# A change to a kernel

A Trainium2 kernel in raw Bass. Each change is traced through the code before it is run; then its result is given, and at the end why.

## The inputs

From the reference program:

~~~python
kernel_name = 'mk_seq_preln_d1_jaxref_r4_f01435'
_drawn_inputs = setup_inputs
def setup_inputs(seed: int=0):
    np.random.seed(seed)
    _w = jnp.asarray
    def _L0_attn_setup():
        import jax, jax.numpy as jnp
        import numpy as np
        BLOCK_H = 32
        BLOCK_W = 32
        N_FEAT = 1024
        K_FEAT = 1024
        key = jax.random.key(seed)
        k1, k2, k3 = jax.random.split(key, 3)
        data = jax.random.normal(k1, (4, 256, K_FEAT), dtype=jnp.float32)
        weight = jax.random.normal(k2, (N_FEAT, K_FEAT), dtype=jnp.float32) * 0.02
        nb, kb = (N_FEAT // BLOCK_H, K_FEAT // BLOCK_W)
        block_pattern = jax.random.randint(k3, (nb, kb), 0, 2, dtype=jnp.int32)
        mask = jnp.repeat(jnp.repeat(block_pattern, BLOCK_H, axis=0), BLOCK_W, axis=1)
        return {'data': data, 'weight': weight, 'mask': mask}
    _L0_attn_in = _L0_attn_setup()
    def _L0_ffn_setup():
        import jax, jax.numpy as jnp
        import numpy as np
        TOP_K = 2
        key = jax.random.key(seed)
        k0, k1, k2 = jax.random.split(key, 3)
        B, S, D, H, E = (4, 512, 1024, 1024, 8)
        sc = 1.0 / np.sqrt(D).astype(np.float32)
        x = jax.random.normal(k0, (B, S, D), dtype=jnp.float32)
        W_gate = jax.random.normal(k1, (D, E), dtype=jnp.float32) * sc
        b_gate = jnp.zeros((E,), dtype=jnp.float32)
        W_e = jax.random.normal(k2, (E, D, H), dtype=jnp.float32) * sc
        b_e = jnp.zeros((E, H), dtype=jnp.float32)
        return {'x': x, 'W_gate': W_gate, 'b_gate': b_gate, 'W_e': W_e, 'b_e': b_e}
    _L0_ffn_in = _L0_ffn_setup()
    _d = {'L0_attn_data': _L0_attn_in['data'], 'L0_attn_weight': _L0_attn_in['weight'], 'L0_attn_mask': _L0_attn_in['mask'], 'L0_ffn_W_gate': _L0_ffn_in['W_gate'], 'L0_ffn_b_gate': _L0_ffn_in['b_gate'], 'L0_ffn_W_e': _L0_ffn_in['W_e'], 'L0_ffn_b_e': _L0_ffn_in['b_e']}
    _x0 = _d['L0_attn_data']
    _d['L0_attn_data'] = jax.random.normal(jax.random.fold_in(jax.random.key(seed), 1), (4, 512, 1024), dtype=_x0.dtype)
    del _x0
    return _d
def setup_inputs(seed=0):
    import zlib
    import numpy as np
    out = dict(_drawn_inputs(seed))
    spreads = {'L0_ffn_b_gate': (0.0, 0.1), 'L0_ffn_b_e': (0.0, 0.1)}
    factors = {}
    for name, (base, spread) in spreads.items():
        noise = np.random.default_rng([zlib.crc32(name.encode()), seed]).standard_normal(out[name].shape)
        drawn = base * np.exp(spread * noise) if base else spread * noise
        out[name] = jnp.asarray(drawn.astype(out[name].dtype))
    for name, factor in factors.items():
        out[name] = (out[name] * factor).astype(out[name].dtype)
    return out
~~~

## The kernel

This version passes the check below. Parts that the changes do not touch are left out, as marked.

~~~python
from contextlib import ExitStack
import concourse.bass as bass
from concourse import mybir
F32 = mybir.dt.float32
F32R = mybir.dt.float32r
F16 = mybir.dt.float16
BF16 = mybir.dt.bfloat16
I32 = mybir.dt.int32
U16 = mybir.dt.uint16
ALU = mybir.AluOpType
ACT = mybir.ActivationFunctionType
AX = mybir.AxisListType
P = 128
EPS = 1e-5
TOP_K = 2
HI, LO = 0, 1
PASSES = [(HI, HI), (HI, LO), (LO, HI)]
def build(nc, data, weight, w_gate, b_gate, w_e, b_e, data_t, weight_t, mask_blocks, out):
    N_TOK, D = data.shape
    N_EXP, _, H = w_e.shape
    KT = D // P
    NB = N_TOK // P
    HALF = 512
    NH = H // HALF
    NT = D // P
    SUB = 32
    NSUB = D // SUB
    JB = N_TOK // P
    NC = N_EXP * JB
    N_BLOCKS = (TOP_K * N_TOK + N_EXP * (P - 1)) // P
    EARLY = 2
    TAIL = 24
# ... lines 33 to 35 left out
    N_LATE = N_BLOCKS - EARLY
    LAST = N_BLOCKS - 1
    assert (SNAP + 1) * P * TOP_K >= EARLY * P * N_EXP and SNAP < NB - 3
    assert D == 1024 and H == D and weight.shape == (D, D) and NC == P and N_EXP == 8
    HD = D // 2
    N_QUART = 4
    QUARTER = D // N_QUART
    ctx = ExitStack()
    with ctx:
        x2_rows = nc.dram_tensor("x2_rows", (N_TOK, D), F32, kind="Internal").ap()
        x2_planes = nc.dram_tensor("x2_planes", (N_TOK, 2 * D), U16, kind="Internal").ap()
        cursor = [(nc.sbuf_base + 63) // 64 * 64]
        def at(name, shape, dt, offset):
            return nc.alloc_sbuf_tensor_at(name, shape, dt, offset=offset)
        def sb(name, shape, dt):
            size = 1
            for s in shape[1:]:
                size *= s
            size *= 2 if dt == F16 else 4
            t = at(name, shape, dt, cursor[0])
            cursor[0] += (size + 31) // 32 * 32
            return t
        slot_base = cursor[0]
        slots = sb("slots", [P, 2, 2, KT, H], F32R)
        slot_bytes = 2 * KT * H * 4
        w_stage = at("w_stage", [P, NT, D], F32, slot_base)
        mask_stage = at("mask_stage", [P, NT, D], I32, slot_base + NT * D * 4)
        row_stage = at("row_stage", [P, NT, D], F32, slot_base + NT * D * 4)
        w0_stage = at("w0_stage", [P, KT, H], F32, slot_base + slot_bytes // 2)
        wT = at("wT", [P, 2, KT, D], F32R, slot_base + slot_bytes)
        raw_offset = cursor[0]
        raw = sb("raw", [P, 2, H], F32)
        bias_offset = cursor[0]
        planes = [at("planes_even", [P, 2, D], U16, raw_offset), at("planes_odd", [P, 2, D], U16, bias_offset + H * 4)]
        bias_slot = sb("bias_slot", [P, 2, H], F32)
        xb = sb("xb", [P, 2, D], F32)
        xr_offset = cursor[0]
        xr = sb("xr", [P, 2, D], F32)
        xT = sb("xT", [P, 2, 2, KT, P], F32R)
        x2 = sb("x2", [P, 2, D], F32)
        x2T = sb("x2T", [P, KT, P], F32)
        ident = sb("ident", [P, P], F32)
        group = sb("group", [P, P], BF16)
        tri = sb("tri", [P, P], F16)
        ones16 = sb("ones16", [P, P], F16)
        lane = sb("lane", [P, P], F16)
        own = sb("own", [P, N_EXP], F32)
        first_col = sb("first_col", [P, 1], F32)
        tri_e = sb("tri_e", [P, N_EXP, N_EXP], F32)
        upto = sb("upto", [P, N_EXP], F32)
        eminus = sb("eminus", [P, 2], F32)
        spare = sb("spare", [P, 1], F32)
        half_neg = sb("half_neg", [P, 1], F32)
# ... lines 89 to 102 stand in the diff
        foldedT = sb("foldedT", [P, QUARTER], F32)
        blocks_k = sb("blocks_k", [P, KT, NSUB], BF16)
        blocks_n = sb("blocks_n", [P, KT, P // SUB], F16)
        share4 = sb("share4", [P, FIRST, N_EXP], F32)
        logit4 = sb("logit4", [P, FIRST, N_EXP], F32)
        rank4 = sb("rank4", [P, FIRST, N_EXP], F32)
        chosen4 = sb("chosen4", [P, FIRST, N_EXP], F16)
        chosen_tok4 = sb("chosen_tok4", [P, FIRST, N_EXP], F32)
        pos_i4 = sb("pos_i4", [P, FIRST, N_EXP], I32)
        pos_r4 = sb("pos_r4", [P, FIRST, N_EXP], I32)
        pos_j4 = sb("pos_j4", [P, FIRST, N_EXP], I32)
        assert cursor[0] <= rows_b_offset + D * 4
        cursor[0] = end
# ... lines 116 to 125 left out
        low_bits = sb("low_bits", [P, N_EXP], I32)
        high_bits = sb("high_bits", [P, N_EXP], I32)
        bg = sb("bg", [P, N_EXP], F32)
        st = sb("st", [P, 2, 6], F32)
        mv = sb("mv", [P, 2, 2], F32)
        rs = sb("rs", [P, 2], F32)
        share = sb("share", [P, N_EXP], F32)
        logit = sb("logit", [P, N_EXP], F32)
        gt = sb("gt", [P, N_EXP, N_EXP], F32)
        eq = sb("eq", [P, N_EXP, N_EXP], F32)
        rank = sb("rank", [P, N_EXP], F32)
        chosen = sb("chosen", [P, N_EXP], F16)
        chosen_tok = sb("chosen_tok", [P, 2, N_EXP], F32)
        count = sb("count", [P, N_EXP], F32)
# ... lines 140 to 146 stand in the diff
        rows_a_offset = cursor[0]
        rows_a = sb("rows_a", [P, D], F32)
        eq4 = at("eq4", [P, FIRST, N_EXP, N_EXP], F32, rows_a_offset)
        gt4 = at("gt4", [P, FIRST, N_EXP, N_EXP], F32, rows_a_offset + FIRST * N_EXP * N_EXP * 4)
        count_max = sb("count_max", [P, 1], F32)
        is_max = sb("is_max", [P, N_EXP], F32)
        best = sb("best", [P, 1], F32)
        first = sb("first", [P, N_EXP], F32)
        first_no = sb("first_no", [P, 1], F32)
        others = sb("others", [P, N_EXP], F32)
        expert_at = sb("expert_at", [P, N_EXP], I32)
# ... lines 158 to 160 left out
        order_row = sb("order_row", [P, N_EXP, JB], F16)
        order_col = sb("order_col", [P, 1], F32)
        ahead = sb("ahead", [P, P], F16)
# ... lines 164 to 168 left out
        tok_early = sb("tok_early", [P, EARLY], I32)
        end, cursor[0] = cursor[0], xr_offset
# ... lines 171 to 173 left out
        act_c16 = sb("act_c16", [P, 2], F16)
        queueT = sb("queueT", [P, P], F32)
        pick = sb("pick", [P, N_LATE], F32)
        meta_in = sb("meta_in", [P, N_LATE + N_EXP], F16)
        empty = sb("empty", [P, N_LATE], F32)
        tok_of = sb("tok_of", [P, N_LATE], I32)
        e_of = sb("e_of", [P, N_LATE], I32)
        slot_of = sb("slot_of", [P, N_LATE], I32)
        ready_of = sb("ready_of", [P, N_LATE], I32)
        through = sb("through", [P, N_EXP], I32)
        pace = sb("pace", [P, KT // 2, N_EXP - 1], I32)
# ... lines 185 to 194 stand in the diff
            if t < FIRST:
                return w_stage[:, 2 + t, cols]
            return (xr[:, 0, cols], x2T[:].rearrange("p k t -> p (k t)")[:, cols], xr[:, 1, cols])[t % 3]
        def uses_of(ring, t):
            return len([u for u in range(FIRST, t) if u % 3 == ring])
        def raw_t(t):
            place = {2: 0, 3: 1, 4: 6, 5: 7}.get(t)
            return xb[:, t % 2, :] if place is None else w_stage[:, place, :]
        spread = row_hot[:].rearrange("p e r -> p (e r)").rearrange("p (r q) -> p r q", q=P)
        sum_row = raw[:, 1, :]
# ... lines 205 to 232 left out
        def sem(name):
            return ctx.enter_context(nc.semaphore(name))
        def even_odd(name):
            return [sem(name + "_even"), sem(name + "_odd")]
        s_first, s_const, s_vconst = sem("s_first"), sem("s_const"), sem("s_vconst")
        s_wg, s_bg = sem("s_wg"), sem("s_bg")
        s_spare = sem("s_spare")
        s_w = [sem(f"s_w{r}") for r in range(NT)]
        s_m = [sem(f"s_m{r}") for r in range(NT)]
        l_x, l_raw, l_bias = (even_odd(n) for n in ("l_x", "l_raw", "l_bias"))
        l_x0 = [sem(f"l_x0_{t}") for t in range(FIRST + 2)]
        l_xr0 = [sem(f"l_xr0_{t}") for t in range(FIRST)]
        l_x1f = sem("l_x1f")
        s_r = [sem(f"s_r{r}") for r in range(NT)]
        l_xr, l_x1 = ([sem(f"{n}_{i}") for i in range(3)] for n in ("l_xr", "l_x1"))
        l_w0 = [sem(f"l_w0_{kt}") for kt in range(KT)]
        l_x2, l_add = (even_odd(n) for n in ("l_x2", "l_add"))
        l_gather = [sem(f"l_gather{i}") for i in range(3)]
        l_planes_in = even_odd("l_planes_in")
        c_sum, c_blocks, c_blocks_n, c_wlo = sem("c_sum"), sem("c_blocks"), sem("c_blocks_n"), sem("c_wlo")
        c_spread, c_spread_n, c_repeat = sem("c_spread"), sem("c_spread_n"), sem("c_repeat")
        c_masked, c_whi, c_rows = sem("c_masked"), sem("c_whi"), sem("c_rows")
        c_diag, c_sums, c_srow = sem("c_diag"), sem("c_sums"), sem("c_srow")
        c_cor, c_sown, c_shift = sem("c_cor"), sem("c_sown"), sem("c_shift")
        c_top4, c_place = sem("c_top4"), sem("c_place")
        c_mean1, c_sq1, c_t1, c_xhi, c_xlo = sem("c_mean1"), sem("c_sq1"), sem("c_t1"), sem("c_xhi"), sem("c_xlo")
        c_mm, c_res, c_st2, c_ln2 = sem("c_mm"), sem("c_res"), sem("c_st2"), sem("c_ln2")
        c_rs1, c_rs2 = sem("c_rs1"), sem("c_rs2")
        c_prep, c_part, c_fold, c_gw = sem("c_prep"), sem("c_part"), sem("c_fold"), sem("c_gw")
        c_fold_out, c_unfold = sem("c_fold_out"), sem("c_unfold")
        c_gate, c_gated, c_logit = sem("c_gate"), sem("c_gated"), sem("c_logit")
        c_top, c_pos, c_hot, c_ids, c_queue = sem("c_top"), sem("c_pos"), sem("c_hot"), sem("c_ids"), sem("c_queue")
        c_tab_d, c_tab_p = sem("c_tab_d"), sem("c_tab_p")
        c_hi0, c_lo0, c_split = sem("c_hi0"), sem("c_lo0"), sem("c_split")
        c_turn, c_rhi, c_rlo, c_half = sem("c_turn"), sem("c_rhi"), sem("c_rlo"), sem("c_half")
# ... lines 268 to 274 stand in the diff
        FIRST_KNOWN, FIRST_TOK = 4, 15
        HI0_AT = {10: (0,), 11: (1, 2), 12: (3,), 13: (4, 5), 14: (6,), 15: (7,)}
        GATHER_AT = NB - 2
        def by_dma(b):
            return b > EARLY + 2 and (b % 2 == 1 or b >= TAIL)
        def turns_of_pe(b):
            return len([c for c in range(1, b + 1) if not by_dma(c)])
# ... lines 282 to 291 stand in the diff
            return 3 if b % 2 == 1 else SPARE_RING
        def plane_rows_of(b):
            return len([c for c in range(1, b + 1) if by_dma(c) and c % 2 == b % 2])
# ... lines 295 to 302 stand in the diff
            return t - FIRST + 1
        def x_side(t):
            return psT[:, 0, :, :] if t == NB else raw_t(t).rearrange("p (k t) -> p k t", t=P)
        block = ctx.enter_context(nc.Block())
        NFIRST, NIDENT = 8, 5
        NCONST = 14
        NVCONST = 7
        WARM = (32, 24)
        PAIR = NT // NH
        @block.sync
        def _(eng):
            def load_x(t):
                if t in (2, 3, 4, 5):
                    eng.wait_ge(c_wlo, {2: 1, 3: 2, 4: 7, 5: 8}[t])
                elif t in (6, 7):
                    eng.wait_ge(c_xlo, t - 5)
                    eng.wait_ge(c_gate, t - 5)
                elif t >= 8:
                    eng.wait_ge(c_xlo, t - 1)
                    eng.wait_ge(c_gate, t - 1)
                landed = l_x0[t] if t < FIRST + 2 else l_x[t % 2]
                eng.dma_start(raw_t(t), data_t[t]).then_inc(landed, 16)
            def load_rows(t):
                if t < FIRST:
                    eng.wait_ge(c_wlo, 3 + t)
                elif t >= FIRST + 3:
                    eng.wait_ge(l_x1[t % 3], 16 * uses_of(t % 3, t))
                    eng.wait_ge(c_ln2, t - 2)
                landed = l_xr0[t] if t < FIRST else l_xr[t % 3]
                eng.dma_start(resid(t), data[t * P:(t + 1) * P, :]).then_inc(landed, 16)
# ... lines 333 to 348 left out
            def store_planes(t):
                eng.wait_ge(c_planes, t + 1)
# ... lines 351 to 386 left out
            def expert_of(place):
                return eng.value_load(expert_at[0:1, place:place + 1], min_val=0, max_val=N_EXP - 1)
# ... lines 389 to 410 left out
                eng.wait_ge(l_planes[p], 16 * (NB // 2))
            eng.wait_ge(c_sown, NH * (NB - FIRST))
            eng.wait_ge(c_sums, NH)
            eng.wait_ge(c_cor, NH * FIRST)
            for place in range(1, N_EXP):
                expert = expert_of(place)
                for kt in range(KT):
                    n = KT * (place - 1) + kt
                    if n >= 2:
                        eng.wait_ge(c_split, 2 * KT + 2 * (n - 1))
# ... lines 421 to 433 stand in the diff
                a, b = PASSES[i]
                for kt in range(KT):
                    last = eng.matmul(psum, xT[:, p, a, kt, :], moving(b, kt), start=(i == 0 and kt == 0 and not seeded),
                                      stop=(i == len(PASSES) - 1 and kt == KT - 1), skip_group_check=seeded)
                return last
            def products(psum, p, moving, seeded=False):
                for i in range(len(PASSES)):
                    last = one_pass(i, psum, p, moving, seeded)
                return last
            def w_half(n):
# ... lines 444 to 491 left out
            def enqueue(t):
# ... lines 493 to 495 left out
                for e in range(N_EXP):
                    last = eng.matmul(psQ[:, e * JB:(e + 1) * JB], row_hot[:, e, :], blk_tok[:, e, :],
                                      start=(t == 0 and e == 0), stop=(t == NB - 1), skip_group_check=True)
                last.then_inc(c_ids, 1)
# ... lines 500 to 511 left out
            def row_of_sums(n):
                eng.wait_ge(c_diag, PAIR * (n + 1))
                eng.wait_ge(c_res, NH + n + 1)
                eng.matmul(psT[:, 0, PAIR * n:PAIR * (n + 1), :].rearrange("p r n -> p (r n)"), ones[:],
                           diagonals[:, PAIR * n:PAIR * (n + 1), :].rearrange("p r n -> p (r n)"),
                           start=True, stop=True).then_inc(c_sums, 1)
            def gate(t):
# ... lines 519 to 522 left out
                for kt in range(KT):
                    q = kt % N_QUART
                    last = eng.matmul(psG[32 * q:32 * q + 32, 0:P], gates[:, kt, :], raw_t(t)[:, kt * P:(kt + 1) * P],
                                      start=(kt < N_QUART), stop=(kt >= KT - N_QUART))
                last.then_inc(c_gate, 1)
            def logits(t):
# ... lines 529 to 533 left out
                elif t > FIRST:
                    eng.wait_ge(c_top, TOP * (t - FIRST - 1) + 2)
                eng.matmul(psL4[:, t, :] if t < FIRST else psL, gated[:], fold, start=True, stop=True).then_inc(c_logit, 1)
# ... lines 537 to 635 left out
            last.then_inc(c_unfold, 1)
# ... lines 637 to 639 left out
            eng.matmul(psV, ones[:], fold_part[:], start=True, stop=True).then_inc(c_unfold, 1)
# ... lines 641 to 691 left out
            def transpose_rows(b):
                eng.wait_ge(l_gather[turns_of_pe(b) % 3], 16 * (turns_of_pe(b) // 3 + 1))
                if b == 0:
                    eng.wait_ge(c_sq1, NB)
                elif b == 1:
                    eng.wait_ge(c_xlo, NB + 1)
                elif b == 2:
                    eng.wait_ge(c_queue, 1)
                else:
                    eng.wait_ge(c_rhi, 2 * (b - 2))
                for kt in range(KT):
                    last = eng.transpose(psT[:, turn_bank(b), kt, :], rows_of(b, slice(kt * P, (kt + 1) * P)), ident[:])
                last.then_inc(c_t1 if b == 0 else c_turn, 1)
            eng.sem_inc(c_half, NH)
# ... lines 706 to 741 left out
            eng.wait_ge(c_rhi, 1)
# ... lines 743 to 754 left out
            for b in range(EARLY, N_BLOCKS):
                if b > EARLY and b + 1 < N_BLOCKS and not by_dma(b + 1):
                    transpose_rows(b + 1)
                s = eng.value_load(slot_of[0:1, b - EARLY:b - EARLY + 1], min_val=0, max_val=1)
                ready = eng.value_load(ready_of[0:1, b - EARLY:b - EARLY + 1], min_val=2 * KT, max_val=2 * KT * N_EXP)
                eng.wait_ge(c_rhi, 2 * b if by_dma(b) else 2 * b - 1)
                eng.wait_ge(c_split, ready)
                for n in range(NH):
                    cols = slice(n * HALF, (n + 1) * HALF)
# ... lines 764 to 773 left out
        def _(eng):
            def x_hi(t):
                if t == NB:
                    eng.wait_ge(c_t1, 1)
                elif t < FIRST + 2:
# ... lines 779 to 783 left out
                eng.activation(xT[:, t % 2, HI, :, :], x_side(t), ACT.Copy).then_inc(c_xhi, 1)
            def block_sums(c):
# ... lines 786 to 788 left out
                eng.activation(rows_a[:], mask_stage[:, c, :], ACT.Copy, accum_out=block_sum[:, c:c + 1]).then_inc(c_sum, 1)
# ... lines 790 to 792 left out
                eng.activation(blocks_k[:, c, :], diagonal[:], ACT.Copy, scale=block_sum[:, c:c + 1]).then_inc(c_blocks, 1)
            def w_hi(c):
                eng.wait_ge(c_masked, c + 1)
                eng.activation(wT[:, HI, c, :], w_stage[:, c, :], ACT.Copy).then_inc(c_whi, 1)
            def mean1(t):
# ... lines 798 to 807 left out
                eng.activation(junk(t), resid(t), ACT.Copy, scale=-1.0 / D, accum_out=minus_mean1[:, t:t + 1]).then_inc(c_mean1, 1)
# ... lines 809 to 817 left out
            def sum_diagonal(r):
                eng.wait_ge(c_rows, r + 1)
                eng.activation(diagonals[:, r, :], ident[:], ACT.Copy, scale=row_sum[:, r:r + 1]).then_inc(c_diag, 1)
            def copy_sums():
                eng.wait_ge(c_sums, NH)
                eng.activation(sum_row, psT[:, 0, :, :].rearrange("p k t -> p (k t)"), ACT.Copy).then_inc(c_srow, 1)
            def fold_out():
                eng.wait_ge(c_fold, 1)
                eng.activation(foldedT[:], psF, ACT.Copy).then_inc(c_fold_out, 1)
            def seed_mean(t, n):
# ... lines 828 to 831 left out
                eng.activation(psO[:, n, :], sum_row[:, n * HALF:(n + 1) * HALF], ACT.Copy,
                               scale=minus_mean1[:, t:t + 1]).then_inc(c_sown, 1)
            def gate_out(t):
                eng.wait_ge(c_gate, t + 1)
                if t > 0:
                    eng.wait_ge(c_logit, t)
                eng.activation(gated[:], psG[:, 0:P], ACT.Copy).then_inc(c_gated, 1)
            def split_planes(t):
# ... lines 840 to 842 left out
                elif t == 1:
                    eng.wait_ge(c_sums, NH)
                else:
                    eng.wait_ge(l_planes[t % 2], 16 * (t // 2))
                eng.activation(planes[t % 2][:], x2[:, t % 2, :].bitcast(U16).rearrange("p (d h) -> p h d", h=2), ACT.Copy).then_inc(c_planes, 1)
            def norm2(t):
                if t >= 2:
                    eng.wait_ge(l_x2[t % 2], 16 * (t // 2))
                    eng.wait_ge(c_planes, t - 1)
# ... lines 852 to 855 left out
            eng.activation(spread.rearrange("p r (g s) -> p (r g) s", s=SUB),
                           diagonal[:].unsqueeze(2).to_broadcast([P, NSUB, SUB]), ACT.Copy).then_inc(c_repeat, 1)
# ... lines 858 to 941 left out
            def seed_half(b, slot, n):
                cols = slice(n * HALF, (n + 1) * HALF)
# ... lines 944 to 951 left out
                eng.activation(psO[:, n, :], bias, ACT.Copy).then_inc(c_seed, 1)
            for i in range(LOOP, NB + 1):
# ... lines 954 to 966 left out
                if i < NB:
                    for kt in HI0_AT.get(i, ()):
                        eng.wait_ge(l_w0[kt], 16)
                        if kt == 0:
                            eng.wait_ge(l_x1f, 16 * FIRST)
                            eng.wait_ge(c_gate, FIRST + 2)
                            eng.wait_ge(c_xlo, FIRST + 2)
                            eng.wait_ge(c_ln2, FIRST)
                        eng.activation(slots[:, 0, HI, kt, :], w0_stage[:, kt, :], ACT.Copy).then_inc(c_hi0, 1)
                    gate_out(i)
                if i + 1 < NB:
                    stats1(i + 1)
                    seed_mean(i + 1, 0)
                if i < NB:
# ... lines 981 to 997 stand in the diff
            def rows_hi(b):
                eng.wait_ge(c_turn, turns_of_pe(b))
                if b >= 2:
                    eng.wait_ge(c_half, NH * b)
                else:
                    eng.wait_ge(c_mm, NH * NB)
                eng.activation(xT[:, b % 2, HI, :, :], psT[:, turn_bank(b), :, :], ACT.Copy).then_inc(c_rhi, 1)
                if b == 1:
                    eng.wait_ge(l_x1[1], 16 * uses_of(1, NB))
                else:
                    eng.wait_ge(c_rlo, b - 1)
                eng.activation(x2T[:], psT[:, turn_bank(b), :, :], ACT.Copy).then_inc(c_rhi, 1)
            def biases_of(b):
                if b < EARLY:
                    return None
                if b == EARLY:
                    eng.wait_ge(c_tab_d, 15)
                slot = eng.value_load(slot_of[0:1, b - EARLY:b - EARLY + 1], min_val=0, max_val=1)
# ... lines 1016 to 1022 stand in the diff
                    rows_hi(b + 1)
                if b + 1 < N_BLOCKS and by_dma(b + 1):
                    join_rows(b + 1)
                if b >= 2:
                    eng.wait_ge(l_add[b % 2], 16 * (b // 2))
                for n in range(NH):
                    eng.wait_ge(c_half, NH * (b + 1) + n + 1)
                    eng.activation(xb[:, b % 2, n * HALF:(n + 1) * HALF], psO[:, n, :], ACT.Relu,
                                   scale=1.0 / TOP_K).then_inc(c_out, 1)
                    if b + 1 < N_BLOCKS:
# ... lines 1033 to 1041 stand in the diff
        def _(eng):
            eng.wait_ge(s_first, NIDENT)
            eng.tensor_reduce(diagonal[:], ident[:].rearrange("p (q x) -> p x q", q=N_QUART), AX.X, ALU.add).then_inc(c_prep, 1)
            eng.memset(count[:], 0.0).then_inc(s_vconst, 1)
            eng.memset(two[:], float(TOP_K)).then_inc(s_vconst, 1)
            eng.memset(psF, 0.0).then_inc(s_vconst, 1)
            eng.memset(gates[:, :, 2 * N_EXP:], 0.0).then_inc(c_gw, 1)
            eng.wait_ge(s_const, NCONST - 1)
            eng.tensor_reduce(eminus[:, 0:1], upto[:], AX.X, ALU.add).then_inc(s_vconst, 1)
            eng.wait_ge(s_vconst, 4)
            eng.tensor_scalar(eminus[:, 1:2], eminus[:, 0:1], -1.0, 1.0, ALU.mult, ALU.add).then_inc(s_vconst, 1)
            eng.tensor_scalar(first_col[:], eminus[:, 0:1], float(P * JB), float(-P * JB * N_EXP), ALU.mult, ALU.add).then_inc(s_vconst, 1)
            eng.wait_ge(s_vconst, 6)
            eng.scalar_tensor_tensor(first_col[:], spare[:], float(P), first_col[:], ALU.mult, ALU.add).then_inc(s_vconst, 1)
            def stats2_half(t, n):
# ... lines 1057 to 1062 left out
                eng.bn_stats(st[:, n, :], resid(t, slice(n * HD, (n + 1) * HD))).then_inc(c_st2, 1)
# ... lines 1064 to 1072 left out
            def residual(t, n):
                cols = slice(n * HALF, (n + 1) * HALF)
# ... lines 1075 to 1079 left out
            def correct(t, n):
                cols = slice(n * HALF, (n + 1) * HALF)
# ... lines 1082 to 1087 left out
            def top2(t):
                g = group_of(t)
                base = TOP * (g - 1)
                eng.wait_ge(c_logit, t + 1)
# ... lines 1092 to 1120 left out
            def hots(t, pos_r, pos_j, toks):
                if t > 0:
                    eng.wait_ge(c_hot, HOT * t)
                    eng.wait_ge(c_ids, t)
                eng.tensor_tensor(blk_hot[:], lane[:, 0:JB].unsqueeze(1).to_broadcast([P, N_EXP, JB]),
                                  pos_j.unsqueeze(2).to_broadcast([P, N_EXP, JB]), ALU.is_equal).then_inc(c_hot, 1)
                eng.tensor_tensor(row_hot[:], lane[:].unsqueeze(1).to_broadcast([P, N_EXP, P]),
# ... lines 1128 to 1130 left out
            def take_places(t):
# ... lines 1132 to 1141 left out
                eng.tensor_tensor(pos_j[:], pos_i[:], high_bits[:], ALU.logical_shift_right).then_inc(c_place, 1)
# ... lines 1143 to 1148 left out
            def top2_first():
# ... lines 1150 to 1154 left out
                eng.wait_ge(c_logit, FIRST)
# ... lines 1156 to 1184 left out
            def places_first():
# ... lines 1186 to 1192 left out
                eng.tensor_tensor(pos_j4[:], pos_i4[:], high_bits[:].unsqueeze(1).to_broadcast(group4), ALU.logical_shift_right).then_inc(c_place, 1)
# ... lines 1194 to 1197 left out
            def read_queue():
                eng.wait_ge(c_ids, NB)
                eng.tensor_copy(queue[:], psQ).then_inc(c_queue, 1)
            def pick_first():
# ... lines 1202 to 1207 left out
                eng.scalar_tensor_tensor(first[:], lanes, float(-N_EXP), is_max[:], ALU.add, ALU.mult).then_inc(c_pick, 1)
# ... lines 1209 to 1211 left out
                eng.tensor_scalar(first_no[:], best[:], float(N_EXP), None, ALU.add).then_inc(c_first, 1)
# ... lines 1213 to 1219 left out
                eng.tensor_scalar(moved[:], first[:], first_no[:, 0:1], float(-JB), ALU.mult, ALU.mult).then_inc(c_first, 1)
                eng.wait_ge(c_first, 5)
                eng.scalar_tensor_tensor(moved[:, 0:1], first_no[:], float(JB), moved[:, 0:1], ALU.mult, ALU.add).then_inc(c_first, 1)
# ... lines 1223 to 1233 left out
                eng.tensor_scalar(late[:], order_col[:], float(EARLY), None, ALU.is_ge).then_inc(c_first, 1)
                eng.tensor_scalar(upto_place[:], lanes, float(N_EXP - 1), place[:, 0:1], ALU.subtract, ALU.is_ge).then_inc(c_first, 1)
            def early_tokens():
                eng.wait_ge(c_ids, SNAP + 1)
# ... lines 1238 to 1242 left out
                eng.tensor_scalar(tok_early[:], first_tok[:], -1.0, float(N_TOK), ALU.mult, ALU.add).then_inc(c_first, 1)
# ... lines 1244 to 1263 left out
            def gate_columns():
                eng.wait_ge(s_wg, 16)
                eng.tensor_reduce(wg_part[:], wg[:].rearrange("p k e -> p e k"), AX.X, ALU.add).then_inc(c_part, 1)
                eng.tensor_copy(gates[:, :, 0:N_EXP], wg[:]).then_inc(c_gw, 1)
            def fold_parts():
                eng.wait_ge(c_unfold, 1)
                folded = psU.rearrange("p (c q x) -> p q c x", q=N_QUART, x=32)[:, :, :, 0:N_EXP]
                eng.tensor_copy(gates[:, :, N_EXP:2 * N_EXP].rearrange("p (q c) e -> p q c e", q=N_QUART), folded).then_inc(c_gw, 1)
                eng.wait_ge(c_gw, 3)
                eng.tensor_reduce(fold_part[:], gates[:, :, N_EXP:2 * N_EXP].rearrange("p k e -> p e k"), AX.X, ALU.add).then_inc(c_part, 1)
            def fold_centre():
                eng.wait_ge(c_unfold, 2)
                eng.tensor_copy(wg_sum[:], psW).then_inc(c_gw, 1)
                eng.wait_ge(c_part, 2)
                eng.scalar_tensor_tensor(gates[:, :, N_EXP:2 * N_EXP], psV.unsqueeze(1).to_broadcast([P, KT, N_EXP]), -1.0 / D,
                                         gates[:, :, N_EXP:2 * N_EXP], ALU.mult, ALU.add).then_inc(c_gw, 1)
# ... lines 1280 to 1427 left out
            eng.scalar_tensor_tensor(tok_of[:], empty[:], float(N_TOK), psG[:, 64:64 + N_LATE], ALU.add, ALU.subtract).then_inc(c_tab_d, 1)
            eng.wait_ge(c_tab_p, 4)
            eng.tensor_scalar(e_of[:], psM[:, 0:N_LATE], float(N_EXP - 1), None, ALU.add).then_inc(c_tab_d, 1)
            eng.tensor_scalar(through[:], psM[:, N_LATE:], float(NH), float(NH * (1 + EARLY)), ALU.mult, ALU.add).then_inc(c_tab_d, 1)
            eng.wait_ge(c_tab_d, 12)
            eng.tensor_scalar(slot_of[:], e_of[:], 1, None, ALU.bitwise_and).then_inc(c_tab_d, 1)
            eng.tensor_scalar(ready_of[:], e_of[:], 1.0, float(2 * KT), ALU.add, ALU.mult).then_inc(c_tab_d, 1)
            for n in range(NH):
                eng.tensor_scalar(tok_half[:, n:n + 1], tok_col(LAST), float(NH), float(n), ALU.mult, ALU.add).then_inc(c_tok_half, 1)
            eng.wait_ge(c_mm, NH * NB)
            for kt in range(KT):
                if kt == KT - 1:
                    eng.wait_ge(l_bias[1], 16)
                split_chunk(1, kt)
            eng.wait_ge(c_tab_d, 15)
            for j in range(KT // 2):
                eng.scalar_tensor_tensor(pace[:, j, :], through[:, 0:N_EXP - 1], float(j), through[:, 1:N_EXP],
                                         ALU.add, ALU.min).then_inc(c_pace, 1)
            eng.wait_ge(c_pace, KT // 2)
            for j in range(KT // 2):
                eng.scalar_tensor_tensor(turn_no[:, j, :], through[:, 1:N_EXP], -2.0, pace[:, j, :],
# ... lines 1449 to 1464 stand in the diff
                        when = pace[0:1, kt // 2, e - 2:e - 1]
                        used = eng.value_load(when, min_val=NH, max_val=NH * (N_BLOCKS + 1))
                        eng.wait_ge(c_half, used)
                    if kt == KT - 1:
                        eng.wait_ge(l_bias[e % 2], 16 * (e // 2 + 1))
                    split_chunk(e, kt)
        @block.gpsimd
        def _(eng):
            eng.memset(ident[:], 0.0).then_inc(s_first, 1)
            eng.memset(group[:], 1.0).then_inc(s_first, 1)
# ... lines 1475 to 1509 left out
            def inverse_std1(t):
# ... lines 1511 to 1513 left out
                eng.tensor_scalar(rs[:, 0:1], squares1[:, t:t + 1], 1.0 / D, EPS, ALU.mult, ALU.add).then_inc(c_rs1, 1)
# ... lines 1515 to 1526 left out
                eng.tensor_scalar(drop, mean, -1.0, None, ALU.mult).then_inc(c_rs2, 1)
                eng.wait_ge(c_rs2, RS2 * t + 1)
                eng.tensor_tensor(inverse, rs[:, 1:2], half_neg[:], ALU.pow).then_inc(c_rs2, 1)
                eng.wait_ge(c_rs2, RS2 * t + 3)
                eng.tensor_scalar(shift, mean, inverse, -1.0, ALU.mult, ALU.mult).then_inc(c_rs2, 1)
            def gather_rows(b):
                if by_dma(b):
                    if turns_of_dma(b) == 1:
                        eng.wait_ge(c_clear, 1)
                        for p in range(2):
                            eng.wait_ge(l_planes[p], 16 * (NB // 2))
# ... lines 1538 to 1544 stand in the diff
                    return
                if b == 3:
                    eng.wait_ge(c_t1, 1)
                elif b > 3:
                    eng.wait_ge(c_turn, turns_of_pe(b) - 3)
                known = (SNAP + 1) * P if b < EARLY else N_TOK
                eng.indirect_dma_start(rows_of(b), None, x2_rows[0:known, :],
                                       bass.IndirectOffsetOnAxis(ap=tok_col(b), axis=0),
                                       bounds_check=known - 1, oob_is_err=False).then_inc(l_gather[turns_of_pe(b) % 3], 16)
            for t in range(FIRST):
                inverse_std1(t)
# ... lines 1556 to 1580 left out
            def rows_lo(b):
                eng.wait_ge(c_rhi, 2 * b)
                eng.tensor_tensor(xT[:, b % 2, LO, :, :], x2T[:], xT[:, b % 2, HI, :, :].bitcast(F32), ALU.subtract).then_inc(c_rlo, 1)
            def add_rows(b):
                if b > 0:
                    eng.wait_ge(l_add[(b - 1) % 2], 16 * ((b - 1) // 2 + 1))
                eng.wait_ge(c_out, NH * (b + 1))
                eng.indirect_dma_start(out, bass.IndirectOffsetOnAxis(ap=tok_col(b), axis=0),
                                       xb[:, b % 2, :], None, bounds_check=N_TOK - 1, oob_is_err=False,
                                       compute_op=ALU.add).then_inc(l_add[b % 2], 16)
            halves_out = out.rearrange("t (n h) -> (t n) h", n=NH)
            def add_last_rows():
                b = LAST
                eng.wait_ge(l_add[(b - 1) % 2], 16 * ((b - 1) // 2 + 1))
                eng.wait_ge(c_tok_half, NH)
                for n in range(NH):
                    eng.wait_ge(c_out, NH * b + n + 1)
                    eng.indirect_dma_start(halves_out, bass.IndirectOffsetOnAxis(ap=tok_half[:, n:n + 1], axis=0),
                                           xb[:, b % 2, n * HALF:(n + 1) * HALF], None, bounds_check=NH * N_TOK - 1, oob_is_err=False,
                                           compute_op=ALU.add).then_inc(l_add[b % 2], 16)
            rows_lo(1)
            eng.wait_ge(l_x1f, 16 * FIRST)
            for p in range(3):
                eng.wait_ge(l_x1[p], 16 * uses_of(p, NB))
            for p in range(2):
                eng.wait_ge(l_x2[p], 16 * (NB // 2))
            eng.wait_ge(s_spare, 16)
            eng.wait_ge(c_tab_d, 11)
            gather_rows(2)
            gather_rows(3)
            eng.wait_ge(c_planes, NB)
            eng.memset(x2[:, 1, :], 0.0).then_inc(c_clear, 1)
            add_rows(0)
# ... lines 1614 to 1633 stand in the diff
    import concourse.bacc as bacc
    from concourse.bass_utils import run_bass_kernel_spmd
    nc = bacc.Bacc("TRN2", target_bir_lowering=False, num_devices=1)
    B, S, D = inputs["L0_attn_data"].shape
    arrays, args = {}, []
    for name in _INS:
        a = np.ascontiguousarray(inputs[name])
        if name == "L0_attn_data":
            a = a.reshape(B * S, D)
        if name == "L0_ffn_W_gate":
            a = np.ascontiguousarray(a.reshape(D // P, P, -1).transpose(1, 0, 2)).reshape(P, -1)
        arrays[name] = a
        args.append(nc.dram_tensor(name, a.shape, mybir.dt.from_np(a.dtype), kind="ExternalInput").ap())
    blocks = arrays["L0_attn_data"].reshape(-1, P, D // P, P)
    arrays["data_t"] = np.ascontiguousarray(blocks.transpose(0, 3, 2, 1)).reshape(-1, P, D)
    arrays["weight_t"] = np.ascontiguousarray(arrays["L0_attn_weight"].T)
    squares = np.asarray(inputs["L0_attn_mask"]).reshape(D // 32, 32, D // 32, 32)
    arrays["mask_blocks"] = np.ascontiguousarray(squares.transpose(2, 0, 1, 3)).reshape(D, D)
    for name in ("data_t", "weight_t", "mask_blocks"):
        args.append(nc.dram_tensor(name, arrays[name].shape, mybir.dt.from_np(arrays[name].dtype), kind="ExternalInput").ap())
    args.append(nc.dram_tensor("rows_out", (B * S + P, D), F32, kind="ExternalOutput").ap())
    build(nc, *args)
    r = run_bass_kernel_spmd(nc, [arrays], core_ids=[0])
    return r.results[0]["rows_out"][:B * S].reshape(B, S, D)
~~~

## The check

Each version is built for the chip and then run in the instruction-level simulator with its race detector on. The run must end, and the outputs must be finite and agree with the reference within bounds. A version can fail by a data race, a semaphore race, a deadlock, NaN or inf, wrong values, a read of memory that it has not written, or a refusal by the build. The simulator fills memory that was never written with NaN and refuses most reads of bytes that still belong to an earlier tile. The race detector takes semaphore waits and drains, with what follows from them, as order. Queue order serves between TensorE's matmuls and transposes, except in the row-tile case below; on another engine it does not order a compute instruction's write after an earlier compute instruction's read, whatever the distance. It also counts as data races, when nothing orders them, two engines on one PSUM bank and 32-partition quadrant, reads included; two matmuls from different row tiles of one tiling mode into one bank and quadrant; and two Pool instructions in which different Q7 cores both read or both write the same 16 partitions, the cores being counted from each operand's start partition. A wait on an engine's compute instruction covers its earlier compute instructions. Most reads of SBUF or PSUM bytes last written under another tensor's name are refused, padding included.

## Change 1, to the kernel above

~~~diff
--- before.py
+++ after.py
@@ -89,14 +89,17 @@
         wg = sb("wg", [P, KT, N_EXP], F32)
         wg_part = sb("wg_part", [P, N_EXP], F32)
         wg_sum = sb("wg_sum", [P, N_EXP], F32)
-        gates = sb("gates", [P, KT, 32], F32)
         diagonal = sb("diagonal", [P, NSUB], F32)
         fold = diagonal[:, 0:2 * N_EXP]
         off_group = sb("off_group", [P, P // SUB], F32)
         block_sum = sb("block_sum", [P, KT], F32)
         row_sum = sb("row_sum", [P, NT], F32)
+        routing_offset = cursor[0]
+        row_hot = sb("row_hot", [P, N_EXP, P], F16)
+        gates = sb("gates", [P, KT, 32], F32)
         gated = sb("gated", [P, P], F32)
         ones = sb("ones", [P, P], F32)
+        assert cursor[0] == routing_offset + D * 4
         rows_b_offset = cursor[0]
         rows_b = sb("rows_b", [P, D], F32)
         end, cursor[0] = cursor[0], rows_b_offset
@@ -140,7 +143,6 @@
         pos_i = sb("pos_i", [P, N_EXP], I32)
         pos_r = sb("pos_r", [P, N_EXP], I32)
         pos_j = sb("pos_j", [P, N_EXP], I32)
-        row_hot = sb("row_hot", [P, N_EXP, P], F16)
         blk_hot = sb("blk_hot", [P, N_EXP, JB], F16)
         blk_tok = sb("blk_tok", [P, N_EXP, JB], F16)
         queue = sb("queue", [P, NC], F32)
@@ -185,10 +187,11 @@
         turn_part = sb("turn_part", [P, KT // 2, N_EXP - 1], I32)
         turn_no = sb("turn_no", [P, KT // 2, N_EXP - 1], I32)
         tail_no = sb("tail_no", [P, KT // 2, N_EXP - 1], I32)
-        after_turn = sb("after_turn", [P, KT // 2, N_EXP - 1], I32)
+        tail_part = sb("tail_part", [P, KT // 2, N_EXP - 1], I32)
+        after_turn = [sb(f"after_turn_{p}", [P, KT // 2, N_EXP - 1], I32) for p in ("even", "odd")]
         tok_half = sb("tok_half", [P, NH], I32)
         assert cursor[0] <= xr_offset + D * 4 and end <= nc.sbuf_usable_end
-        turned = at("turned", [P, 2 * KT, P], U16, xr_offset + D * 4)
+        turned = [at("turned_even", [P, 2 * KT, P], U16, routing_offset), at("turned_odd", [P, 2 * KT, P], U16, xr_offset + D * 4)]
         def rows_of(b, cols=slice(0, D)):
             return (rows_a[:, cols], rows_b[:, cols], x2[:, 0, cols], x2[:, 1, cols])[ring_of(b)]
         def resid(t, cols=slice(0, D)):
@@ -268,7 +271,8 @@
         c_out, c_seed, c_bits = sem("c_out"), sem("c_seed"), sem("c_bits")
         c_first, c_pick = sem("c_first"), sem("c_pick")
         c_pace = sem("c_pace")
-        c_planes, c_clear, l_turn = sem("c_planes"), sem("c_clear"), sem("l_turn")
+        c_planes, c_clear = sem("c_planes"), sem("c_clear")
+        l_turn = even_odd("l_turn")
         l_planes = even_odd("l_planes")
         c_tok_half = sem("c_tok_half")
         ST, TOP, PLACE, HOT, RS1, RS2, GATES = 3, 11, 4, 3, 2, 4, 5
@@ -282,10 +286,16 @@
         def turns_of_dma(b):
             return len([c for c in range(1, b + 1) if by_dma(c)])
         def gather_lead(b):
-            return 4 if by_dma(b) and not by_dma(b - 1) else 3
-        def turn_lead(b):
-            return 2 if by_dma(b - 1) else 3
-        SPARE_RING = turns_of_pe(TAIL - 6) % 3
+            return 4 if by_dma(b) else 3
+        SPARE_TURN = turns_of_pe(TAIL - 2) - 2
+        SPARE_RING = SPARE_TURN % 3
+        def turned_by(b):
+            return turned[turns_of_dma(b) % 2][:]
+        def landed(b):
+            k = turns_of_dma(b)
+            return l_turn[k % 2], 16 * (1 + (k + 1) // 2)
+        def block_turned(k):
+            return [b for b in range(N_BLOCKS) if by_dma(b)][k - 1]
         def ring_of(b):
             if not by_dma(b):
                 return turns_of_pe(b) % 3
@@ -295,8 +305,6 @@
         N_TURNS = turns_of_dma(TAIL - 1)
         assert TAIL % 2 == 0 and not by_dma(TAIL - 2)
         assert [b for b in range(TAIL) if by_dma(b)] == list(range(5, 5 + 2 * N_TURNS, 2))
-        def added_by_end(p):
-            return (N_BLOCKS - 1 - p) // 2 + 1 + (NH - 1 if p == LAST % 2 else 0)
         def turn_bank(b):
             return 0 if b == 0 else (b + 1) % 2
         def group_of(t):
@@ -421,13 +429,19 @@
                     if kt % 2 == 0 and n > KT:
                         pair = n // 2 - 1
                         if n == KT + 2:
-                            eng.wait_ge(c_pace, KT + 7)
-                        turned_by = after_turn[0:1, pair % (KT // 2), pair // (KT // 2) - 1:pair // (KT // 2)]
-                        eng.wait_ge(l_turn, eng.value_load(turned_by, min_val=16, max_val=16 * (turns_of_dma(LAST) + 1)))
+                            eng.wait_ge(c_pace, KT + 11)
+                        place_pair = (slice(0, 1), pair % (KT // 2), slice(pair // (KT // 2) - 1, pair // (KT // 2)))
+                        landed_by = [eng.value_load(after_turn[p][place_pair], min_val=16, max_val=16 * (turns_of_dma(LAST) + 1))
+                                     for p in range(2)]
+                        for p in range(2):
+                            eng.wait_ge(l_turn[p], landed_by[p])
                     eng.dma_start(raw[:, kt % 2, :], w_rows(expert, kt)).then_inc(l_raw[kt % 2], 16)
                 load_bias(place, expert)
             for p in range(2):
-                eng.wait_ge(l_add[p], 16 * added_by_end(p))
+                added = (N_BLOCKS - 1 - p) // 2 + 1
+                if p == LAST % 2:
+                    added += NH - 1
+                eng.wait_ge(l_add[p], 16 * added)
         @block.tensor
         def _(eng):
             def one_pass(i, psum, p, moving, seeded=False):
@@ -981,17 +995,24 @@
                     split_planes(i - 1)
             def turn_rows(b):
                 eng.wait_ge(l_planes_in[b % 2], 16 * plane_rows_of(b))
-                if turns_of_dma(b) == 1:
+                k = turns_of_dma(b)
+                if k == 1:
                     eng.wait_ge(l_x1[2], 16 * uses_of(2, NB))
                     eng.wait_ge(c_ln2, NB)
+                elif k == 2:
+                    eng.wait_ge(c_ids, NB)
+                    eng.wait_ge(c_gate, NB)
+                    eng.wait_ge(c_logit, NB)
+                    eng.wait_ge(c_sums, NH)
+                    eng.wait_ge(c_unfold, 2)
                 else:
-                    eng.wait_ge(c_rhi, 2 * (b + 1 - turn_lead(b)))
-                eng.dma_start_transpose(turned[:], rows_of(b).bitcast(U16)).then_inc(l_turn, 16)
+                    eng.wait_ge(c_rhi, 2 * block_turned(k - 2))
+                eng.dma_start_transpose(turned_by(b), rows_of(b).bitcast(U16)).then_inc(l_turn[k % 2], 16)
             def join_rows(b):
-                eng.wait_ge(l_turn, 16 * (turns_of_dma(b) + 1))
+                eng.wait_ge(*landed(b))
                 eng.wait_ge(c_rlo, b - 1)
                 eng.activation(x2T[:].bitcast(U16).rearrange("p k (t h) -> p h (k t)", h=2),
-                               turned[:].rearrange("p (h k) t -> p h (k t)", h=2), ACT.Copy).then_inc(c_rhi, 1)
+                               turned_by(b).rearrange("p (h k) t -> p h (k t)", h=2), ACT.Copy).then_inc(c_rhi, 1)
                 eng.wait_ge(c_rhi, 2 * b - 1)
                 eng.wait_ge(c_half, NH * b)
                 eng.activation(xT[:, b % 2, HI, :, :], x2T[:], ACT.Copy).then_inc(c_rhi, 1)
@@ -1016,7 +1037,8 @@
                 ready = eng.value_load(ready_of[0:1, b - EARLY:b - EARLY + 1], min_val=2 * KT, max_val=2 * KT * N_EXP)
                 eng.wait_ge(c_split, ready)
                 return slot
-            eng.sem_inc(l_turn, 16)
+            for p in range(2):
+                eng.sem_inc(l_turn[p], 16)
             rows_hi(1)
             for b in range(N_BLOCKS):
                 if 1 < b + 1 < N_BLOCKS and b != 1 and not by_dma(b + 1):
@@ -1033,9 +1055,8 @@
                         if n == 0:
                             slot = biases_of(b + 1)
                         seed_half(b + 1, slot, n)
-                    for c in (b + 2, b + 3):
-                        if n == 0 and c < N_BLOCKS and by_dma(c) and c - b == turn_lead(c):
-                            turn_rows(c)
+                    if n == 0 and b + 3 < N_BLOCKS and by_dma(b + 3):
+                        turn_rows(b + 3)
                     if b == 1 and n == 0:
                         rows_hi(b + 1)
         @block.vector
@@ -1449,16 +1470,22 @@
                                          ALU.add, ALU.min).then_inc(c_pace, 1)
             eng.wait_ge(c_pace, KT)
             eng.tensor_scalar(turn_part[:], turn_no[:], -3.0, None, ALU.add).then_inc(c_pace, 1)
-            eng.tensor_scalar(after_turn[:], turn_no[:], float(3 - 2 * TAIL), 0.0, ALU.add, ALU.max).then_inc(c_pace, 1)
+            eng.tensor_scalar(tail_part[:], turn_no[:], float(5 - 2 * TAIL), 0.0, ALU.add, ALU.max).then_inc(c_pace, 1)
             eng.wait_ge(c_pace, KT + 2)
             eng.tensor_scalar(turn_no[:], turn_part[:], 2, None, ALU.logical_shift_right).then_inc(c_pace, 1)
-            eng.tensor_scalar(tail_no[:], after_turn[:], 1, None, ALU.logical_shift_right).then_inc(c_pace, 1)
+            eng.tensor_scalar(tail_no[:], tail_part[:], 1, None, ALU.logical_shift_right).then_inc(c_pace, 1)
             eng.wait_ge(c_pace, KT + 4)
             eng.scalar_tensor_tensor(turn_part[:], turn_no[:], float(N_TURNS), tail_no[:], ALU.min, ALU.add).then_inc(c_pace, 1)
             eng.wait_ge(c_pace, KT + 5)
             eng.tensor_scalar(turn_no[:], turn_part[:], float(turns_of_dma(LAST)), 1.0, ALU.min, ALU.add).then_inc(c_pace, 1)
             eng.wait_ge(c_pace, KT + 6)
-            eng.tensor_scalar(after_turn[:], turn_no[:], 16.0, None, ALU.mult).then_inc(c_pace, 1)
+            eng.tensor_scalar(turn_part[:], turn_no[:], 1.0, None, ALU.add).then_inc(c_pace, 1)
+            eng.tensor_scalar(tail_no[:], turn_no[:], 1, None, ALU.logical_shift_right).then_inc(c_pace, 1)
+            eng.wait_ge(c_pace, KT + 8)
+            eng.tensor_scalar(tail_part[:], turn_part[:], 1, None, ALU.logical_shift_right).then_inc(c_pace, 1)
+            eng.tensor_scalar(after_turn[1][:], tail_no[:], 1.0, 16.0, ALU.add, ALU.mult).then_inc(c_pace, 1)
+            eng.wait_ge(c_pace, KT + 9)
+            eng.tensor_scalar(after_turn[0][:], tail_part[:], 16.0, None, ALU.mult).then_inc(c_pace, 1)
             for e in range(2, N_EXP):
                 for kt in range(KT):
                     if kt % 2 == 0:
@@ -1538,7 +1565,7 @@
                     elif b == TAIL:
                         eng.wait_ge(c_clear, 2)
                     else:
-                        eng.wait_ge(l_turn, 16 * (turns_of_dma(b - 2) + 1))
+                        eng.wait_ge(*landed(b - 2))
                     eng.indirect_dma_start(rows_of(b).bitcast(U16), None, x2_planes,
                                            bass.IndirectOffsetOnAxis(ap=tok_col(b), axis=0),
                                            bounds_check=N_TOK - 1, oob_is_err=False).then_inc(l_planes_in[b % 2], 16)
@@ -1614,20 +1641,18 @@
             for b in range(1, N_BLOCKS):
                 if b + 1 < N_BLOCKS and not by_dma(b + 1):
                     rows_lo(b + 1)
+                if b == TAIL - 5:
+                    eng.wait_ge(c_turn, SPARE_TURN)
+                    eng.memset(rows_of(TAIL), 0.0).then_inc(c_clear, 1)
                 for c in (b + 3, b + 4):
                     if c < N_BLOCKS and c - b == gather_lead(c):
                         gather_rows(c)
-                if b == TAIL - 4:
-                    eng.wait_ge(c_turn, turns_of_pe(TAIL - 6))
-                    eng.memset(rows_of(TAIL), 0.0).then_inc(c_clear, 1)
                 if b + 1 < N_BLOCKS and by_dma(b + 1):
                     rows_lo(b + 1)
                 if b < LAST:
                     add_rows(b)
                 else:
                     add_last_rows()
-            for p in range(2):
-                eng.wait_ge(l_add[p], 16 * added_by_end(p))
 _INS = ["L0_attn_data", "L0_attn_weight", "L0_ffn_W_gate", "L0_ffn_b_gate", "L0_ffn_W_e", "L0_ffn_b_e"]
 def kernel(**inputs):
     import numpy as np
~~~

### Trace

**Step 1. The hunks.**
- SBUF layout: `row_hot`, `gates`, `gated` and `ones` become neighbours at `routing_offset`; an assert fixes the span at `D * 4`. `row_hot` leaves its old place.
- Overlay on `xr[:, 0]`: adds `tail_part`, and `after_turn` becomes two tensors. `turned` becomes two: even over the routing span, odd over `xr[:, 1]`.
- `l_turn` splits by parity of the turn.
- Helpers: `gather_lead`, `SPARE_TURN`, `turned_by`, `landed`, `block_turned`; `turn_lead` and `added_by_end` go.
- Sync: two loaded thresholds, `c_pace` at `KT + 11`, final `l_add` wait written inline.
- Scalar: `turn_rows` waits, `join_rows`, two `sem_inc`s, transposes always three blocks ahead.
- Vector: the count chain is longer. Pool: `landed(b - 2)`, memset moved to `TAIL - 5`, final wait removed.

**Step 2. Constants.** N_BLOCKS = 5112 // 128 = 39 and LAST = 38. DMA blocks are 5, 7, ..., 23 (turns 1 to 10) and 24 to 38 (turns 11 to 25). PE blocks 1, 2, 3, 4, 6, ..., 22 are turns 1 to 13. `SPARE_TURN` = 13 - 2 = 11, which is block 18, and `SPARE_RING` = 2, which is `x2[:, 0, :]`. The old `turns_of_pe(18)` was also 11.

**Step 3. Space.** `row_hot` takes 8·128·2 = 2048 bytes, `gates` 1024, `gated` 512, `ones` 512: 4096 in all, so the assert holds. `turned_even` is 16·128·2 = 4096. All offsets are multiples of 32, as the transpose's SBUF side needs. The overlay's printed tensors sum, rounded to 32, to 32+512+160+96+5·160+32+4·128+128+256+32 = 2560, against a limit of 4096; that leaves 1536 for lines 171 to 173, which are left out. Rechecking: 32+512 = 544, 704, 800, then 1600 after the five 160s, 1632, 2144, 2272, 2528, 2560. The growth is 256 bytes. The total cannot be closed from print, though the slack is ample for ordinary rows.

**Step 4. Does the first even transpose overwrite live data?** Turn 2 is block 7, issued by ScalarE at b = 4. `row_hot` is last read by `enqueue(15)`, giving `c_ids` 16. `gates` is last read by `gate(15)`, giving `c_gate` 16. `gated` is read by `logits(15)`, giving `c_logit` 16. `ones` is read by `row_of_sums` (`c_sums` 2) and by the psV matmul (`c_unfold` 2). `turn_rows` waits for all five. Could a left-out line read `ones` later for the tables? By b = 4 ScalarE has also passed `eng.wait_ge(c_tab_d, 15)` and several `c_half` waits, which cover earlier Vector and TensorE work. The last writers of `row_hot`, `gates` and `gated` (VectorE for the first two, ScalarE for `gated`) precede those readers through `c_hot`, `c_gw` and `c_gated`. Nothing printed reads these names after block 4. Turn 1 goes to `turned_odd` with the old `l_x1[2]` and `c_ln2` waits on `xr[:, 1]`.

**Step 5. Reuse of each buffer.** Turn k ≥ 3 waits `c_rhi >= 2 * block_turned(k - 2)`. Block b's pair of activations takes `c_rhi` to 2b, and the first of them reads `turned_by(b)`. k = 3 (block 9) waits for 10; `join_rows(5)` ran at b = 4 and the turn issues at b = 6. k = 12 (block 25) waits for 46; `join_rows(23)` opens iteration 22, and the turn follows in 22. k = 25 (block 38) waits for 72; `join_rows(36)` opens iteration 35, where the turn sits. The write is ordered after the read each time, with no wait on a later instruction.

**Step 6. The counts of `l_turn`.** After its `sem_inc` each starts at 16. `landed(5)`: k = 1, odd, 32. `landed(23)`: k = 10, even, 16·6 = 96, and five even turns plus the start give 96. `landed(24)`: k = 11, odd, 112, and six odd turns plus the start agree. Could two turns of one parity fill one count together? Turn k needs the join of k - 2, which waited on `landed`, so one is in flight per semaphore. Two transposes of opposite parity may now overlap. The Trainium skill's DMA page warns of corruption between different transposing streams; all transposes issued from ACT are one stream, and no second one is printed.

**Step 7. Gathers and the spare row.** At Pool b = 19 the wait is `c_turn >= 11`: block 18, last PE reader of `x2[:, 0]`, is transposed, and its gather landed before that. The memset brings `c_clear` to 2. `gather_rows(22)` and `(23)` follow; at b = 20, c = 24 has lead 4 and waits `c_clear` 2. Block 26's gather at b = 22 waits `landed(24)`, so the transpose has read the row. Every c is met once: PE blocks at lead 3, DMA blocks at lead 4, with block 24 no longer at 3. `l_planes_in` has one gather per parity in flight for the same reason.

**Step 8. Do ScalarE and Pool block each other?** ScalarE at b issues `turn_rows(b + 3)`, needing the gather issued in Pool's iteration b - 1. That gather waits `landed(b + 1)`, issued by ScalarE at b - 2, and follows `add_rows(b - 2)`, fed by ScalarE's outputs at b - 2. `join_rows(b + 1)` needs `rows_lo(b)` from Pool's iteration b - 1, after the same gather. At the seam, b = 21: gather 24 is in Pool's 20, behind `add_rows(19)`. All dependencies point backwards.

**Step 9. Sync's dynamic waits.** With m = min(through - 2, pace), turns = min(min((m-3)>>2, 10) + (max(m-43, 0)>>1), 25). Block c issues once `c_half` reaches 2(c-2)+1 = 2c-3. The formula demands block 3+2i only if m ≥ 4i+3 = 2c-3, and block 23+i only if m ≥ 2i+43 = 2c-3. Samples: m = 43 gives block 23, m = 44 no more, m = 45 block 24. ScalarE also needs the weights of block c-2 first; m ≤ 2X, where X blocks use the earlier experts, gives c ≤ X+1, so those are already loaded. The loaded pair lags one behind, so `c_half` has reached the pace value. No cycle.

**Step 10. The Vector chain.** For n turns, `turn_no` = n+1. `tail_part` = (n+2)>>1, times 16, is the even threshold; `tail_no` = (n+1)>>1, plus 1, times 16, is the odd one. n = 0 gives 16 and 16, n = 1 gives 16 and 32, n = 25 gives 208 and 224, matching step 6. The `c_pace` increments end at KT+11. Each rewrite of `turn_part`, `tail_no` and `tail_part` follows waits at KT+6, KT+6 and KT+8 that cover the earlier reads; `after_turn[0]` waits KT+9, which is `tail_part`.

**Step 11. Removed parts.** Pool's closing `l_add` wait is gone, but Sync still waits for 16·21 and 16·19, the full counts. Local variables named `landed` in `load_x` and `load_rows` shadow the helper only there.

**Step 12. Weighing.** No fault appears. The riskiest access is the transpose into `turned_even` over `row_hot`, `gates`, `gated` and `ones`, closed by the five waits under `elif k == 2`. What remains uncertain is in left-out lines: overlay space and any late user of `ones`. The forecast is that it passes.

Verdict before the run: it passes the check (chance of passing: 90 in 100).

### Result

The version passed the check. It also gave the right result on a Trainium2 chip.

## Why change 1 passed

A near version failed with a semaphore race:

~~~text
SemaphoreRace: Activation (I-13975) increments semaphore 230:l_turn from 176 to 192 and is not ordered after Pool (I-16765)'s wait for it >= 176, which can be met by Activation (I-13927) (incremented it to 176) and also by this update: on hardware the wait may pass after either.
~~~

From that version to this one (the hunks that bear on the fault; 4 others are left out):

~~~diff
--- before.py
+++ after.py
@@ -271,5 +272,6 @@
         c_first, c_pick = sem("c_first"), sem("c_pick")
         c_pace = sem("c_pace")
-        c_planes, c_clear, l_turn = sem("c_planes"), sem("c_clear"), sem("l_turn")
+        c_planes, c_clear = sem("c_planes"), sem("c_clear")
+        l_turn = even_odd("l_turn")
         l_planes = even_odd("l_planes")
         c_tok_half = sem("c_tok_half")
@@ -290,4 +292,7 @@
         def turned_by(b):
             return turned[turns_of_dma(b) % 2][:]
+        def landed(b):
+            k = turns_of_dma(b)
+            return l_turn[k % 2], 16 * (1 + (k + 1) // 2)
         def block_turned(k):
             return [b for b in range(N_BLOCKS) if by_dma(b)][k - 1]
@@ -1000,7 +1008,7 @@
                 else:
                     eng.wait_ge(c_rhi, 2 * block_turned(k - 2))
-                eng.dma_start_transpose(turned_by(b), rows_of(b).bitcast(U16)).then_inc(l_turn, 16)
+                eng.dma_start_transpose(turned_by(b), rows_of(b).bitcast(U16)).then_inc(l_turn[k % 2], 16)
             def join_rows(b):
-                eng.wait_ge(l_turn, 16 * (turns_of_dma(b) + 1))
+                eng.wait_ge(*landed(b))
                 eng.wait_ge(c_rlo, b - 1)
                 eng.activation(x2T[:].bitcast(U16).rearrange("p k (t h) -> p h (k t)", h=2),
@@ -1030,5 +1038,6 @@
                 eng.wait_ge(c_split, ready)
                 return slot
-            eng.sem_inc(l_turn, 16)
+            for p in range(2):
+                eng.sem_inc(l_turn[p], 16)
             rows_hi(1)
             for b in range(N_BLOCKS):
@@ -1551,5 +1566,5 @@
                         eng.wait_ge(c_clear, 2)
                     else:
-                        eng.wait_ge(l_turn, 16 * (turns_of_dma(b - 2) + 1))
+                        eng.wait_ge(*landed(b - 2))
                     eng.indirect_dma_start(rows_of(b).bitcast(U16), None, x2_planes,
                                            bass.IndirectOffsetOnAxis(ap=tok_col(b), axis=0),
~~~

The place most easily broken is the completion count of two transposes in flight together. Every transpose is now issued by `turn_rows(b + 3)` in iteration b, and `eng.wait_ge(c_rhi, 2 * block_turned(k - 2))` holds turn k behind the join of turn k - 2 only. Turn 10 (block 23) and turn 11 (block 24) can therefore overlap: turn 11 is issued at b = 21, while `join_rows(23)` opens b = 22.

The near version counted both on one `l_turn`: 16 + 16·10 = 176. Its Pool wait for 176 is likely `gather_rows(25)`, and I-13975, taking 176 to 192, is likely turn 11. The Trainium skill's DMA page gives the rule: a DMA's semaphore gets its 16 from engines that finish independently, so two DMAs sharing a semaphore can fill the count before the first has landed. The message applies that rule.

Here `.then_inc(l_turn[k % 2], 16)` with `landed(b)` separates them. The next increment of the same parity comes from turn k + 2, which waits for the join of turn k; that join waited on `landed`. Turn 12, the next on turn 10's semaphore, also needs block 25's gather through `l_planes_in`.

In the kernel before the change, one `l_turn` sufficed because `turn_lead` was 2 in the tail: block 24's transpose was issued at b = 22, after `join_rows(23)`.

The trace in hindsight. The forecast was right. Step 6 decided it: it asked whether two turns of one parity could fill one count and closed that with turn k needing the join of k - 2. Step 5's waits on `c_rhi` (10, 46, 72) recount correctly, as do 96 and 112 in step 6 and the thresholds in step 10. One clause of step 8 is too broad: where b is a PE block, as it is for every join before the tail's, Pool calls `rows_lo(b)` before the gathers of its iteration b - 1, not after; the step's conclusion stands.

Step 9 takes m as the minimum of `through - 2` and `pace`, which the closing line `ALU.add, ALU.min)` in the diff bears out. Step 3 left lines 171 to 173 unsummed, and steps 4 and 12 left a late user of `ones` open. The passing build, race check and simulator run settle those doubts. The correct result on the chip adds that the overlapping ACT transposes did no visible harm in that run.

To carry over. When a change lets one more DMA of a series be in flight, check whether two of them now increment the same semaphore, and whether, for each wait on that semaphore, every increment the wait does not count is ordered after the wait or after the increments it counts.
